# A change to a kernel

A Trainium2 kernel in raw Bass. Each change is traced through the code before it is run; then its result is given, and at the end why.

## The inputs

From the reference program:

~~~python
kernel_name = 'mk_prb_d1_jaxref_r8_f8fe02'
_drawn_inputs = setup_inputs
def setup_inputs(seed: int=0):
    np.random.seed(seed)
    _w = jnp.asarray
    def _L0_attn_setup():
        import jax, jax.numpy as jnp
        import numpy as np
        B, N, D = (2, 1024, 128)
        H = 16
        HD = D // H
        EPS = 1e-06
        def _feature_map(a):
            return jax.nn.elu(a) + 1.0
        key = jax.random.key(seed)
        ks = jax.random.split(key, 5)
        scale = 1.0 / np.sqrt(D)
        return {'x': jax.random.normal(ks[0], (B, N, D), dtype=jnp.float32), 'Wq': jax.random.normal(ks[1], (D, D), dtype=jnp.float32) * scale, 'Wk': jax.random.normal(ks[2], (D, D), dtype=jnp.float32) * scale, 'Wv': jax.random.normal(ks[3], (D, D), dtype=jnp.float32) * scale, 'Wo': jax.random.normal(ks[4], (D, D), dtype=jnp.float32) * scale}
    _L0_attn_in = _L0_attn_setup()
    def _L0_ffn_setup():
        import jax, jax.numpy as jnp
        import numpy as np
        E, D, F = (8, 128, 512)
        B, S = (4, 256)
        def _layernorm(x, g, b, eps=1e-05):
            mu = jnp.mean(x, axis=-1, keepdims=True)
            var = jnp.var(x, axis=-1, keepdims=True)
            return (x - mu) * jax.lax.rsqrt(var + eps) * g + b
        key = jax.random.key(seed)
        ks = jax.random.split(key, 5)
        return {'input_features': jax.random.normal(ks[0], (B, S, D), jnp.float32), 'centroids': jax.random.normal(ks[1], (E, D), jnp.float32) * 0.1, 'ln_g': jnp.ones((E, D), jnp.float32), 'ln_b': jnp.zeros((E, D), jnp.float32), 'w1': jax.random.normal(ks[2], (E, F, D), jnp.float32) * (1.0 / np.sqrt(D).astype(np.float32)), 'b1': jnp.zeros((E, F), jnp.float32), 'w2': jax.random.normal(ks[3], (E, D, F), jnp.float32) * (1.0 / np.sqrt(F).astype(np.float32)), 'b2': jnp.zeros((E, D), jnp.float32)}
    _L0_ffn_in = _L0_ffn_setup()
    _d = {'L0_attn_x': _L0_attn_in['x'], 'L0_attn_Wq': _L0_attn_in['Wq'], 'L0_attn_Wk': _L0_attn_in['Wk'], 'L0_attn_Wv': _L0_attn_in['Wv'], 'L0_attn_Wo': _L0_attn_in['Wo'], 'L0_ffn_centroids': _L0_ffn_in['centroids'], 'L0_ffn_ln_g': _L0_ffn_in['ln_g'], 'L0_ffn_ln_b': _L0_ffn_in['ln_b'], 'L0_ffn_w1': _L0_ffn_in['w1'], 'L0_ffn_b1': _L0_ffn_in['b1'], 'L0_ffn_w2': _L0_ffn_in['w2'], 'L0_ffn_b2': _L0_ffn_in['b2']}
    _x0 = _d['L0_attn_x']
    _d['L0_attn_x'] = jax.random.normal(jax.random.fold_in(jax.random.key(seed), 1), (16, 256, 128), dtype=_x0.dtype)
    del _x0
    return _d
def setup_inputs(seed=0):
    import zlib
    import numpy as np
    out = dict(_drawn_inputs(seed))
    spreads = {'L0_ffn_ln_g': (1.0, 0.2),
     'L0_ffn_ln_b': (0.0, 0.276),
     'L0_ffn_b1': (0.0, 0.284),
     'L0_ffn_b2': (0.0, 0.1)}
    factors = {'L0_attn_Wq': 7.135, 'L0_attn_Wk': 3.773}
    for name, (base, spread) in spreads.items():
        noise = np.random.default_rng([zlib.crc32(name.encode()), seed]).standard_normal(out[name].shape)
        drawn = base * np.exp(spread * noise) if base else spread * noise
        out[name] = jnp.asarray(drawn.astype(out[name].dtype))
    for name, factor in factors.items():
        out[name] = (out[name] * factor).astype(out[name].dtype)
    return out
~~~

## The kernel

This version passes the check below. Parts that the changes do not touch are left out, as marked.

~~~python
import concourse.bass as bass
from concourse import mybir
from contextlib import ExitStack
def linear_attention_and_routed_experts(
    nc, x_dram, wq_dram, wk_dram, wv_dram, wo_dram, cent_dram, g_dram, b_dram, w1_dram, b1_dram, w2_dram, b2_dram, out_dram,
):
    f32, bf16, f16, i32 = mybir.dt.float32, mybir.dt.bfloat16, mybir.dt.float16, mybir.dt.int32
    ALU = mybir.AluOpType
    ACT = mybir.ActivationFunctionType
    AX = mybir.AxisListType
    P = 128
    NB, NS, D = x_dram.shape
    NTOK = NB * NS
    NT = NTOK // P
    TB = NS // P
    _, FC, E = b1_dram.shape
    F = FC * P
    H = 16
    HD = D // H
    KVW = D + H
    NSTEP = NT + E - 1
    ZW = D + 4
    ZB = ZW + D
    AT_C, AT_ALPHA = D, D + 1
    EPS_LN, EPS_ATT = 1e-5, 1e-6
    CHUNK = (0, 8, 20, 32)
    NCH = len(CHUNK) - 1
    FILLED = 9
    LANE_PARTS = 4
    TC = 12
    XG = 4
    TG = 4
    XN_POOL = 1
    CHOOSE = (0, 16, 28, 32)
    STORES = 4
    NG = NT // TG
    LAG = 1
    V_BANKS = 3
    K_BANKS = 4
    TOKENS_AT = 9
    VALUES_FIRST = 12
    KV_PER_BANK = 3
    AHEAD = 4
    W1_RING = 8
    PARTS = 4
    TH = NT // PARTS
    PER_WORD = 3
    SCALE_LAG = 2
    EARLY = 20
    UNSCATTERED = 24
    LOOK = 3
    ZT_RING = 3
    FFN_AT = NB
    PIECES = 8
    TP = NT // PIECES
    TO_TILES = 1.5 * P * 2.0 ** 23
    WORDS = NSTEP // PER_WORD
# ... lines 58 to 60 left out
    z_dram = nc.dram_tensor("z_rows", (NTOK, ZW), f32, kind="Internal").ap()
    z_t = z_dram.rearrange("(b p j) d -> p b j d", p=P, j=TB)
    zb_dram = nc.dram_tensor("z_base_rows", (NTOK, ZB), f32, kind="Internal").ap()
# ... lines 64 to 66 left out
    with ctx:
        def sb(name, shape, dt=f32):
            return ctx.enter_context(nc.sbuf_tensor(name, shape, dt))
        def sem(name):
            return ctx.enter_context(nc.semaphore(name))
        bank = [ctx.enter_context(nc.psum_tensor(f"bank{i}", [P, 512], f32)) for i in range(8)]
        RANKS, TOKENS, KV = 7, 7, (5, 6, 4, 5, 6, 4)
        ZT, HT = 0, 5
        wq, wk, wo = (sb(n, [P, D]) for n in ("wq", "wk", "wo"))
        cent_wv = sb("cent_wv", [P, E + D])
# ... lines 77 to 80 left out
        ident = sb("ident", [P, P])
        head_mask = sb("head_mask", [P, KVW])
        before = sb("before", [P, P], bf16)
# ... lines 84 to 99 left out
        xnT = sb("xnT", [P, NT * P])
        stats = sb("stats", [P, NT, 6])
        ms_a, ms_b = sb("ms_a", [P, 3, TC]), sb("ms_b", [P, TC])
        mean, var, var_half = (sb(n, [P, NT]) for n in ("mean", "var", "var_half"))
# ... lines 104 to 110 left out
        warm = sb("warm", [P, 1])
        aff_max = sb("aff_max", [P, NT])
        alpha_e = sb("alpha_e", [P, NT])
# ... lines 114 to 130 left out
        word_f, word = sb("word_f", [1, WORDS]), sb("word", [1, WORDS], i32)
        v_all = sb("v_all", [P, NT, E + KVW])
        feat_k = sb("feat_k", [P, NT, D])
        w1_now = feat_k
        kv_all = sb("kv_all", [P, NB, KVW])
        k_neg, k_exp = sb("k_neg", [P, 2, TB * P]), sb("k_exp", [P, K_BANKS, TB * P])
# ... lines 137 to 148 left out
        cent_wv_in, small_in, bias_in, attw_in, w2_in = (sem(n) for n in ("cent_wv_in", "small_in", "bias_in", "attw_in", "w2_in"))
# ... lines 150 to 160 left out
        xt_done, xnT_ready = sem("xt_done"), sem("xnT_ready")
        route, max_ready, sig_exp, chosen_ready, meta_ready = (
            sem(n) for n in ("route", "max_ready", "sig_exp", "chosen_ready", "meta_ready"))
        ranks_done, tok_done, index_ready, expert_ready = (sem(n) for n in ("ranks_done", "tok_done", "index_ready", "expert_ready"))
        lane_ready, tile_val_ready, own_ready = sem("lane_ready"), sem("tile_val_ready"), sem("own_ready")
        v_done, v_copied = sem("v_done"), sem("v_copied")
        k_done, k_neg_ready, k_exp_ready, k_summed, kv_done, kv_ready = (
            sem(n) for n in ("k_done", "k_neg_ready", "k_exp_ready", "k_summed", "kv_done", "kv_ready"))
        q_done, q_neg_ready, q_exp_ready, q_ready = (sem(n) for n in ("q_done", "q_neg_ready", "q_exp_ready", "q_ready"))
# ... lines 170 to 175 left out
        def chunk_of(t):
            return [t < end for end in CHUNK[1:]].index(True)
        def wait_for(eng, s, n):
            if n > 0:
                eng.wait_ge(s, n)
        def hidden_bank(s):
            return 3 - s % 2
        def y_bank(s):
            return 7 - s % 2
        def q_bank(b):
            return bank[1 if b % 2 else (3 if b else 0)]
        def num_bank(b):
            return bank[4 if b % 2 else 7]
        def out_bank(b):
            return bank[{NB - 3: 1, NB - 2: 4, NB - 1: 1}.get(b, 2 if b % 2 else 6)]
        def w1_place(s):
            return w1_now[:, s % W1_RING * FC:(s % W1_RING + 1) * FC, :]
        def one(v, i):
            return v[:, bass.ds(i, 1), 0:D].rearrange("p a d -> p (a d)")
        class Steps:
            def __init__(self, eng):
                self.eng, self.loaded = eng, {}
            def word(self, s):
                w = s // PER_WORD
                if w not in self.loaded:
                    self.loaded[w] = self.eng.value_load(word[0:1, w:w + 1], min_val=0, max_val=256 ** PER_WORD - 1)
                return self.loaded[w], 8 * (s % PER_WORD)
            def expert(self, s):
                v, at = self.word(s)
                return (v >> at) & 7 if at else v & 7
            def tile(self, s):
                v, at = self.word(s)
                return (v >> (at + 3)) & 31
        @block.sync
        def _(sp):
            def load_x(first_t, last_t):
                pairs = slice(first_t // TB, last_t // TB)
                return sp.dma_start(x[:, first_t:last_t, :].rearrange("p (b j) d -> p b j d", j=TB), x_t[:, pairs, :, :])
            for i in range(NT // XG):
                load_x(i * XG, (i + 1) * XG).then_inc(x_in[i], 16)
            for dst, src in ((wk, wk_dram), (wq, wq_dram), (wo, wo_dram)):
                sp.dma_start(dst[:, :], src).then_inc(attw_in, 16)
            for dst, src in ((ln_g, g_dram), (ln_b, b_dram)):
                sp.dma_start(dst[:, :], src).then_inc(small_in, 16)
            sp.dma_start(b1[:, :, :], b1_dram).then_inc(bias_in, 16)
            sp.dma_start(b2[:, :], b2_dram.rearrange("e d -> (e d)").partition_broadcast(P)).then_inc(bias_in, 16)
            sp.dma_start(w2[:, :], w2_dram).then_inc(w2_in, 16)
            sp.wait_ge(aug_ready, 2)
            sp.wait_ge(meta_ready, 2)
            sp.wait_ge(xn_by_pool, NG)
            sp.wait_ge(xn_by_dve, NG)
            for c in range(STORES):
                pairs = slice(c * NB // STORES, (c + 1) * NB // STORES)
                part = slice(c * NT // STORES, (c + 1) * NT // STORES)
                sp.dma_start(z_t[:, pairs, :, :], xn[:, part, :].rearrange("p (b j) d -> p b j d", j=TB)).then_inc(z_out, 16)
            for j in range(TB):
                for c in range(STORES):
                    sp.dma_start(zb_t[:, c * NB // STORES:(c + 1) * NB // STORES, j, 0:ZW],
                                 xn[:, c * NT // STORES + j:(c + 1) * NT // STORES:TB, :]).then_inc(zx_out, 16)
            def fetch_w1(s):
                e = steps.expert(s)
                wait_for(sp, h_done, s - W1_RING + 1)
                sp.dma_start(w1_place(s).rearrange("p c d -> p (c d)"), w1_dram[:, bass.ds(e * F, F)]).then_inc(w1_in[s % W1_RING], 16)
            def store_base(c):
                part = slice(c * TP, (c + 1) * TP)
                sp.wait_ge(base_ready, (c + 1) * TP // TB)
                sp.dma_start(out_t[:, c * TP // TB:(c + 1) * TP // TB, :, :],
                             x[:, part, :].rearrange("p (b j) d -> p b j d", j=TB)).then_inc(base_out, 16)
                for j in range(TB):
                    sp.dma_start(zb_t[:, c * TP // TB:(c + 1) * TP // TB, j, ZW:ZB],
                                 x[:, c * TP + j:(c + 1) * TP:TB, :]).then_inc(zb_out, 16)
            sp.wait_ge(expert_ready, 1)
            sp.wait_ge(kv_done, NB)
            steps = Steps(sp)
            for s in range(W1_RING):
                fetch_w1(s)
            for c in range(PIECES):
                store_base(c)
            for s in range(W1_RING, NSTEP):
                fetch_w1(s)
            sp.wait_ge(base_out, 16 * PIECES)
            sp.wait_ge(y_out, 16 * NT)
# ... lines 258 to 294 left out
            def normalise(gr):
                pool.wait_ge(rstd_ready, chunk_of(gr * TG) + 1)
                for t in range((gr + 1) * TG - XN_POOL, (gr + 1) * TG):
                    last = g.tensor_scalar(xn[:, t, 0:D], x[:, t, :], mean[:, t:t + 1], rstd[:, t:t + 1], ALU.subtract, ALU.mult)
                last.then_inc(xn_by_pool, 1)
# ... lines 300 to 308 left out
            def scale(t):
                pool.wait_ge(gather_in[t % AHEAD], 16 * (t // AHEAD + 1))
                g.tensor_scalar(scaled[:, t, :], rows[:, t, 0:D], rows[:, t, AT_C:AT_C + 1], None, ALU.mult).then_inc(scaled_ready, 1)
# ... lines 312 to 345 left out
        def _(act):
            a = nc.scalar
            def sqrt_of(c):
                part = slice(CHUNK[c], CHUNK[c + 1])
                act.wait_ge(var_ready, c + 1)
                a.activation(std[:, part], var[:, part], ACT.Sqrt, bias=eps_ln[:, 0:1]).then_inc(std_ready, 1)
            def sqrt_of_second():
                act.wait_ge(var_2_ready, 1)
                a.activation(std_2[:, :], var_2[:, :], ACT.Sqrt).then_inc(std_2_ready, 1)
            def copy_xnT(gr):
                act.wait_ge(xt_done, gr + 1)
                a.activation(xnT[:, gr * TG * P:(gr + 1) * TG * P], bank[gr % 2][:, :], ACT.Copy).then_inc(xnT_ready, 1)
            def expand_lanes(q):
                some = slice(q * P // LANE_PARTS, (q + 1) * P // LANE_PARTS)
                a.activation(lane_neg[:, some, :], lane_row[:, some].unsqueeze(2).to_broadcast([P, P // LANE_PARTS, NT]), ACT.Copy)\
                 .then_inc(lane_full, 1)
            def copy_v(b):
                act.wait_ge(v_done, b + 1)
                a.activation(v_all[:, TB * b:TB * (b + 1), 0:E + D],
                             bank[2 + b % V_BANKS][:, 0:TB * (E + D)].rearrange("p (j d) -> p j d", j=TB), ACT.Copy).then_inc(v_copied, 1)
            act.dma_start(cent_wv[:, 0:E], cent_dram).then_inc(cent_wv_in, 16)
            act.dma_start(cent_wv[:, E:E + D], wv_dram).then_inc(cent_wv_in, 16)
            act.wait_ge(rows_ready, 1)
            a.activation(warm[:, :], lane_row[:, 0:1], ACT.Sqrt)
            expand_lanes(0)
            act.wait_ge(eps_ready, 1)
            sqrt_of(0)
            expand_lanes(1)
            expand_lanes(2)
            copy_xnT(0)
            copy_xnT(1)
            sqrt_of(1)
            copy_v(0)
            copy_v(1)
            expand_lanes(3)
            for gr in range(2, NG + LAG):
                if gr < NG:
                    copy_xnT(gr)
                if gr == 2:
                    sqrt_of(2)
                    sqrt_of_second()
                    a.activation(warm[:, :], mean[:, 0:1], ACT.Exp, scale=0.0)
                for j in range(TG // TB):
                    copy_v((gr - LAG) * TG // TB + j)
            act.wait_ge(max_ready, len(CHOOSE) - 1)
            a.activation(alpha_e[:, :], aff_max[:, :], ACT.Exp, scale=-1.0).then_inc(sig_exp, 1)
            def exp_of_k(b):
                part, neg = b % K_BANKS, b % 2
                act.wait_ge(k_done, b + 1)
                wait_for(act, k_summed, b - K_BANKS + 1)
                a.activation(k_neg[:, neg, :], bank[part][:, 0:TB * P], ACT.Relu, scale=-1.0).then_inc(k_neg_ready, 1)
                a.activation(feat_k[:, TB * b:TB * (b + 1), :].rearrange("p j d -> p (j d)"), bank[part][:, 0:TB * P], ACT.Relu)
                act.wait_ge(k_neg_ready, b + 1)
                a.activation(k_exp[:, part, :], k_neg[:, neg, :], ACT.Exp, scale=-1.0).then_inc(k_exp_ready, 1)
            for b in range(NB):
                exp_of_k(b)
            def exp_of_q(b, par):
                act.wait_ge(q_done, b + 1)
                wait_for(act, q_ready, b - 1)
                a.activation(q_neg[:, par, :], q_bank(b)[:, 0:TB * P], ACT.Relu, scale=-1.0).then_inc(q_neg_ready, 1)
                act.wait_ge(q_neg_ready, b + 1)
                a.activation(q_exp[:, par, :], q_neg[:, par, :], ACT.Exp, scale=-1.0).then_inc(q_exp_ready, 1)
            def denominators(b):
                act.wait_ge(num_done, b + 1)
                wait_for(act, rden_ready, b)
                nd = num_bank(b)[:, 0:TB * KVW].rearrange("p (j c) -> p j c", j=TB)
                a.activation(den[:, :, :], nd[:, :, D:KVW], ACT.Copy, bias=EPS_ATT).then_inc(den_ready, 1)
            def copy_headsT(b, par):
                act.wait_ge(ht_done, b + 1)
                a.activation(headsT[:, par, :], bank[HT][:, 0:TB * P], ACT.Copy).then_inc(ht_copied, 1)
            def hidden(s, par, e):
                act.wait_ge(h_done, s + 1)
                for c in range(FC):
                    last = a.activation(hT[:, par, c * P:(c + 1) * P], bank[hidden_bank(s)][:, c * P:(c + 1) * P], ACT.Relu,
                                        bias=b1[:, c, bass.ds(e, 1)])
                last.then_inc(h_ready, 1)
            def copy_rowsT(t):
                if t == 0:
                    act.wait_ge(zx_out, 16 * STORES * TB)
                act.wait_ge(turn_done, t + 1)
                a.activation(rowsT[:, t, 0:D], bank[ZT][:, 0:P], ACT.Copy).then_inc(rowsT_ready, 1)
            act.wait_ge(k_summed, NB - 2)
            act.wait_ge(bias_in, 16 * 2)
            act.wait_ge(expert_ready, 1)
            steps = Steps(act)
            exp_of_q(0, 0)
            exp_of_q(1, 1)
            for j in range(1, FFN_AT + NSTEP):
                s = j - FFN_AT
                if j - 1 < NB:
                    denominators(j - 1)
                if j + 1 < NB:
                    exp_of_q(j + 1, (j + 1) % 2)
                if 0 <= s + LOOK < NT:
                    copy_rowsT(s + LOOK)
                if s >= 0:
                    hidden(s, s % 2, steps.expert(s))
                if 0 <= j - 2 < NB:
# ... lines 444 to 447 left out
        def _(pe):
            t_ = nc.tensor
            pe.wait_ge(ident_ready, 1)
            def transpose_x(gr):
                pe.wait_ge(xn_by_dve, gr + 1)
                pe.wait_ge(xn_by_pool, gr + 1)
                wait_for(pe, xnT_ready, gr - 1)
                for j in range(TG):
                    last = t_.transpose(bank[gr % 2][:, j * P:(j + 1) * P], xn[:, gr * TG + j, 0:D], ident[:, :])
                last.then_inc(xt_done, 1)
            def values(b):
                pe.wait_ge(xnT_ready, TB * b // TG + 1)
                wait_for(pe, v_copied, b - V_BANKS + 1)
                for j in range(TB):
                    t = TB * b + j
                    last = t_.matmul(bank[2 + b % V_BANKS][:, j * (E + D):(j + 1) * (E + D)], xnT[:, t * P:(t + 1) * P], cent_wv[:, :],
                                     start=True, stop=True)
                last.then_inc(v_done, 1)
            for gr in range(NG):
                transpose_x(gr)
                if gr == LAG:
                    pe.wait_ge(cent_wv_in, 16 * 2)
                for b in range((gr - LAG) * TG // TB, (gr - LAG + 1) * TG // TB):
                    if b >= 0:
                        values(b)
            for b in range((NG - LAG) * TG // TB, NB):
                values(b)
            def ranks():
                pe.wait_ge(const_ready, 6)
                pe.wait_ge(chosen_ready, 1)
                hot = chosen[:, :, :].rearrange("p e t -> p (e t)")
                t_.matmul(bank[RANKS][:, 0:E * NT], before[:, :], hot, start=True, stop=True)
                t_.matmul(bank[RANKS][:, E * NT:2 * E * NT], ones[:, :], hot, start=True, stop=True).then_inc(ranks_done, 1)
            def tokens():
                pe.wait_ge(tile_val_ready, 1)
                for t in range(NT):
                    if t % TH == 0:
                        pe.wait_ge(lane_ready, t // TH + 1)
                    last = t_.matmul(bank[TOKENS][:, 0:NT], lane_hot[:, :, t], tile_val[:, :, t],
                                     start=(t == 0), stop=(t == NT - 1))
                last.then_inc(tok_done, 1)
            def project_k(b):
                pe.wait_ge(xnT_ready, NG)
                wait_for(pe, k_exp_ready, b - K_BANKS + 1)
                if 2 <= b < K_BANKS:
                    pe.wait_ge(v_copied, NB)
                for j in range(TB):
                    t = TB * b + j
                    last = t_.matmul(bank[b % K_BANKS][:, j * P:(j + 1) * P], xnT[:, t * P:(t + 1) * P], wk[:, :], start=True, stop=True)
                last.then_inc(k_done, 1)
            def keys_values(b):
                pe.wait_ge(k_summed, b + 1)
                wait_for(pe, kv_ready, (b // KV_PER_BANK - len(KV) // 2 + 1) * KV_PER_BANK)
                at = b % KV_PER_BANK * KVW
                for j in range(TB):
                    last = t_.matmul(bank[KV[b // KV_PER_BANK]][:, at:at + KVW], feat_k[:, TB * b + j, :], v_all[:, TB * b + j, E:E + KVW],
                                     start=(j == 0), stop=(j == TB - 1))
                last.then_inc(kv_done, 1)
            def project_q(b):
                if b <= 2:
                    pe.wait_ge(k_exp_ready, (NB - K_BANKS + 1, NB - K_BANKS + 2, NB)[b])
                wait_for(pe, q_ready, b - 1)
                t_.matmul(q_bank(b)[:, 0:TB * P], wq[:, :], xnT[:, b * (TB * P):(b + 1) * (TB * P)], start=True, stop=True)\
                  .then_inc(q_done, 1)
# ... lines 512 to 523 left out
            def turn_heads(b, par):
                pe.wait_ge(heads_ready, b + 1)
                wait_for(pe, ht_copied, b)
                for j in range(TB):
                    mm = t_.transpose(bank[HT][:, j * P:(j + 1) * P], heads[:, par, j, :], ident[:, :])
                mm.then_inc(ht_done, 1)
            def out_project(b, par):
                pe.wait_ge(ht_copied, b + 1)
                wait_for(pe, base_ready, b - 1)
                if b == NB - 2:
                    pe.wait_ge(heads_ready, NB)
                for j in range(TB):
                    mm = t_.matmul(out_bank(b)[:, j * D:(j + 1) * D], headsT[:, par, j * P:(j + 1) * P], wo[:, :],
                                   start=True, stop=True)
                mm.then_inc(att_done, 1)
# ... lines 539 to 545 left out
            def hidden(s, par):
                pe.wait_ge(zt_ready, s + 1)
                pe.wait_ge(w1_in[s % W1_RING], 16 * (s // W1_RING + 1))
                if s == 1:
                    pe.wait_ge(base_ready, NB - 4)
                for c in range(FC):
                    last = t_.matmul(bank[hidden_bank(s)][:, c * P:(c + 1) * P], w1_now[:, s % W1_RING * FC + c, :], zT[:, s % ZT_RING, :],
                                     start=True, stop=True)
                last.then_inc(h_done, 1)
            def second(s, par, e):
                pe.wait_ge(h_ready, s + 1)
                wait_for(pe, y_own_ready, s - 1)
                if s == 0:
                    pe.wait_ge(heads_ready, NB - 1)
                if s == 1:
                    pe.wait_ge(base_ready, NB - 3)
                for c in range(FC):
                    last = t_.matmul(bank[y_bank(s)][:, 0:D], hT[:, par, c * P:(c + 1) * P],
                                     w2[:, bass.ds(e * (FC * D) + c * D, D)], start=(c == 0), stop=(c == FC - 1))
                last.then_inc(y_done, 1)
            pe.wait_ge(attw_in, 16 * 3)
            pe.wait_ge(aug_ready, 1)
            for b in range(K_BANKS):
                project_k(b)
            ranks()
            for b in range(TOKENS_AT + 1):
                project_k(b + K_BANKS)
                keys_values(b)
            for b in range(TOKENS_AT + 1 + K_BANKS, NB):
                project_k(b)
# ... lines 576 to 585 left out
            for j in range(1, FFN_AT + NSTEP + 1):
# ... lines 587 to 594 left out
                    hidden(s, s % 2)
                if 0 <= j - 2 < NB:
                    turn_heads(j - 2, j % 2)
                if s >= 1:
                    second(s - 1, (s - 1) % 2, steps.expert(s - 1))
                if 0 <= j - 3 < NB:
                    out_project(j - 3, (j - 3) % 2)
        @block.vector
        def _(dve):
            v_ = nc.vector
            def statistics():
                for t in range(NT):
                    if t % XG == 0:
                        dve.wait_ge(x_in[t // XG], 16)
                    ins = v_.bn_stats(stats[:, t, :], x[:, t, :])
                    if t + 1 in CHUNK:
                        ins.then_inc(stat_done, 1)
                    yield
            chained = [0]
            def step(ins, filling):
                chained[0] += 1
                ins.then_inc(chain, 1)
                next(filling, None)
                dve.wait_ge(chain, chained[0])
            def moments(c, filling):
                part = slice(CHUNK[c], CHUNK[c + 1])
                n = CHUNK[c + 1] - CHUNK[c]
                st = stats[:, part, :]
                dve.wait_ge(stat_done, c + 1)
                v_.tensor_tensor(ms_a[:, 0, 0:n], st[:, :, 1], st[:, :, 4], ALU.add)
                v_.tensor_tensor(ms_a[:, 1, 0:n], st[:, :, 1], st[:, :, 4], ALU.subtract)
                step(v_.tensor_tensor(ms_a[:, 2, 0:n], st[:, :, 2], st[:, :, 5], ALU.add), filling)
                v_.tensor_scalar(mean[:, part], ms_a[:, 0, 0:n], 0.5, None, ALU.mult)
                step(v_.scalar_tensor_tensor(ms_b[:, 0:n], ms_a[:, 1, 0:n], 0.25, ms_a[:, 1, 0:n], ALU.mult, ALU.mult), filling)
                v_.scalar_tensor_tensor(var[:, part], ms_a[:, 2, 0:n], 1.0 / D, ms_b[:, 0:n], ALU.mult, ALU.add).then_inc(var_ready, 1)
            def rsqrts(c, filling):
                part = slice(CHUNK[c], CHUNK[c + 1])
                n = CHUNK[c + 1] - CHUNK[c]
                next(filling, None)
                next(filling, None)
                dve.wait_ge(var_ready, c + 1)
                v_.tensor_scalar(var_half[:, part], var[:, part], -0.5, -0.5 * EPS_LN, ALU.mult, ALU.add)
                next(filling, None)
                dve.wait_ge(std_ready, c + 1)
                step(v_.reciprocal(rough[:, part], std[:, part]), filling)
                step(v_.tensor_tensor(nw_a[:, 0:n], rough[:, part], rough[:, part], ALU.mult), filling)
                step(v_.tensor_tensor(nw_b[:, 0:n], nw_a[:, 0:n], var_half[:, part], ALU.mult), filling)
                v_.scalar_tensor_tensor(rstd[:, part], nw_b[:, 0:n], 1.5, rough[:, part], ALU.add, ALU.mult).then_inc(rstd_ready, 1)
                next(filling, None)
                dve.wait_ge(rstd_ready, c + 1)
            def normalise(c):
                for t in range(CHUNK[c], CHUNK[c + 1]):
                    if t % TG < TG - XN_POOL:
                        ins = v_.tensor_scalar(xn[:, t, 0:D], x[:, t, :], mean[:, t:t + 1], rstd[:, t:t + 1], ALU.subtract, ALU.mult)
                        if t % TG == TG - XN_POOL - 1:
                            ins.then_inc(xn_by_dve, 1)
                        yield
            def finish(work):
                for _ in work:
                    pass
# ... lines 655 to 657 left out
            def some(work, n):
                for _ in range(n):
                    next(work)
            seen = statistics()
            some(seen, CHUNK[1])
            moments(0, seen)
            rsqrts(0, seen)
            finish(normalise(0))
            some(seen, CHUNK[2] - CHUNK[1] - FILLED)
            moments(1, seen)
            rsqrts(1, seen)
            rows_1 = normalise(1)
            some(rows_1, TG - XN_POOL)
            finish(seen)
            moments(2, rows_1)
            next(rows_1)
            dve.wait_ge(var_ready, NCH)
            v_.tensor_scalar(var_2[:, :], var[:, :], 1.0 + EPS_LN, EPS_LN * EPS_LN, ALU.mult, ALU.add).then_inc(var_2_ready, 1)
            rsqrts(2, rows_1)
            finish(rows_1)
            finish(normalise(2))
            def second_norm():
                dve.wait_ge(var_2_ready, 1)
                v_.tensor_scalar(var_2_half[:, :], var_2[:, :], -0.5, None, ALU.mult)
                v_.scalar_tensor_tensor(spread[:, :], var[:, :], EPS_LN, rstd[:, :], ALU.add, ALU.mult)
                dve.wait_ge(std_2_ready, 1)
                step(v_.reciprocal(rough_2[:, :], std_2[:, :]), nothing)
                step(v_.tensor_tensor(sq_2[:, :], rough_2[:, :], rough_2[:, :], ALU.mult), nothing)
                step(v_.tensor_tensor(nw_2[:, :], sq_2[:, :], var_2_half[:, :], ALU.mult), nothing)
                step(v_.scalar_tensor_tensor(rstd_2[:, :], nw_2[:, :], 1.5, rough_2[:, :], ALU.add, ALU.mult), nothing)
                v_.tensor_tensor(xn[:, :, AT_C], spread[:, :], rstd_2[:, :], ALU.mult).then_inc(meta_ready, 1)
            steps_done = [0]
            def then(ins):
                steps_done[0] += 1
                ins.then_inc(route, 1)
                dve.wait_ge(route, steps_done[0])
            ahead = upto[:, 0:E * NT].rearrange("p (e t) -> p e t", e=E)
            rank_p = bank[RANKS][:, 0:E * NT].rearrange("p (e t) -> p e t", e=E)
            def choose(c):
                part = slice(CHOOSE[c], CHOOSE[c + 1])
                n = CHOOSE[c + 1] - CHOOSE[c]
                aff = v_all[:, part, 0:E]
                dve.wait_ge(v_copied, CHOOSE[c + 1] // TB)
                v_.tensor_reduce(aff_max[:, part], aff, AX.X, ALU.max).then_inc(max_ready, 1)
                dve.wait_ge(max_ready, c + 1)
                if c == 0:
                    dve.wait_ge(const_ready, 4)
                then(v_.tensor_tensor(rt_a[:, :, part], aff.rearrange("p t e -> p e t"),
                                      aff_max[:, part].unsqueeze(1).to_broadcast([P, E, n]), ALU.is_equal))
                then(v_.tensor_tensor(rt_b[:, :, part], rt_a[:, :, part], rank_e[:, :, part], ALU.mult))
                then(v_.tensor_reduce(first[:, part], rt_b[:, :, part].rearrange("p e t -> p t e"), AX.X, ALU.max))
                last = v_.tensor_tensor(chosen[:, :, part], rank_e[:, :, part], first[:, part].unsqueeze(1).to_broadcast([P, E, n]), ALU.is_equal)
                if c == len(CHOOSE) - 2:
                    last.then_inc(chosen_ready, 1)
            def weights():
                dve.wait_ge(sig_exp, 1)
                then(v_.tensor_scalar(alpha_1[:, :], alpha_e[:, :], 1.0, None, ALU.add))
                v_.reciprocal(xn[:, :, AT_ALPHA:AT_ALPHA + 1], alpha_1[:, :].unsqueeze(2)).then_inc(meta_ready, 1)
            def positions():
                dve.wait_ge(ranks_done, 1)
                total_p = bank[RANKS][:, E * NT:2 * E * NT]
                then(v_.tensor_tensor_scan(upto[:, 1:], ones_f[:, :], total_p, 0.0, ALU.mult, ALU.add))
                then(v_.tensor_tensor(rt_b[:, :, :], ahead, rank_p, ALU.add))
                then(v_.tensor_tensor(rt_a[:, :, :], rt_b[:, :, :], chosen[:, :, :], ALU.mult))
                then(v_.tensor_reduce(pos[:, :], rt_a[:, :, :].rearrange("p e t -> p t e"), AX.X, ALU.add))
                then(v_.tensor_scalar(pos_up[:, :], pos[:, :], -(P - 1) / 2.0, TO_TILES, ALU.add, ALU.add))
                v_.tensor_scalar(hi[:, :], pos_up[:, :], -TO_TILES, None, ALU.add)
                then(v_.scalar_tensor_tensor(lo_neg[:, :], pos_up[:, :], -TO_TILES, pos[:, :], ALU.add, ALU.subtract))
            def hot_tiles():
                dve.wait_ge(starts_full, 2)
                then(v_.tensor_tensor(tile_hot[:, :, :], tile_start[:, :, :], hi[:, :].unsqueeze(1).to_broadcast([P, NT, NT]), ALU.is_equal))
                v_.tensor_tensor(tile_val[:, :, :], tile_hot[:, :, :], token_half[:, :].unsqueeze(1).to_broadcast([P, NT, NT]), ALU.mult)\
                  .then_inc(tile_val_ready, 1)
            def hot_lanes(h):
                dve.wait_ge(lane_full, LANE_PARTS)
                part = slice(h * TH, (h + 1) * TH)
                v_.tensor_tensor(lane_hot[:, :, part], lane_neg[:, :, part], lo_neg[:, part].unsqueeze(1).to_broadcast([P, P, TH]),
                                 ALU.is_equal).then_inc(lane_ready, 1)
            def slot_tokens():
                dve.wait_ge(tok_done, 1)
                v_.tensor_scalar(token_at[:, :], bank[TOKENS][:, 0:NT], float(NTOK // 2), None, ALU.add).then_inc(index_ready, 1)
            def staircase():
                dve.wait_ge(const_ready, 14)
                then(v_.tensor_scalar(starts[:, :], upto[:, NT:(E - 1) * NT + 1:NT], float(NTOK - 1), None, ALU.min))
                then(v_.tensor_tensor(past[:, :, :], reach[:, :, :], starts[:, :].unsqueeze(1).to_broadcast([P, NSTEP, E - 1]), ALU.is_gt))
                v_.tensor_reduce(ex_f[:, :], past[:, :, :], AX.X, ALU.add).then_inc(own_ready, 1)
            def words():
                dve.wait_ge(own_ready, 1)
# ... lines 746 to 749 left out
                then(v_.tensor_reduce(word_f[:, :], code_p[:, :].rearrange("p (w j) -> p w j", j=PER_WORD), AX.X, ALU.add))
                v_.tensor_copy(word[:, :], word_f[:, :]).then_inc(expert_ready, 1)
            def owners():
                then(v_.scalar_tensor_tensor(row_pos[:, :], ex_f[:, :], -float(P), step_pos[:, :], ALU.mult, ALU.add))
                then(v_.tensor_tensor(past[:, :, :], row_pos[:, :].unsqueeze(2).to_broadcast([P, NSTEP, E - 1]),
                                      upto[:, NT:(E - 1) * NT + 1:NT].unsqueeze(1).to_broadcast([P, NSTEP, E - 1]), ALU.is_ge))
                then(v_.tensor_reduce(row_ex[:, :], past[:, :, :], AX.X, ALU.add))
                v_.tensor_tensor(own[:, :], row_ex[:, :], ex_f[:, :], ALU.is_equal).then_inc(own_ready, 1)
            choose(0)
            second_norm()
            for c in range(1, len(CHOOSE) - 2):
                choose(c)
            dve.wait_ge(const_ready, 8)
            v_.tensor_copy(token_half[:, :], token_no[:, :]).then_inc(starts_full, 1)
            choose(len(CHOOSE) - 2)
            weights()
            positions()
            hot_tiles()
# ... lines 768 to 784 left out
            def scale(t):
                dve.wait_ge(gather_in[t % AHEAD], 16 * (t // AHEAD + 1))
                dve.wait_ge(turn_done, t - EARLY + 1)
                v_.tensor_scalar(scaled[:, t % EARLY, :], rows[:, t, 0:D], rows[:, t, AT_C:AT_C + 1], None, ALU.mult).then_inc(scaled_late, 1)
            def add_base(t):
                v_.tensor_tensor(rows[:, t, 0:D], rows[:, t, 0:D], rows[:, t, ZW:ZB], ALU.add).then_inc(late_ready, 1)
# ... lines 791 to 806 left out
            def add_attention(b):
                dve.wait_ge(att_done, b + 1)
                two = x[:, b * TB:(b + 1) * TB, :]
                v_.tensor_tensor(two, out_bank(b)[:, 0:TB * D].rearrange("p (j d) -> p j d", j=TB), two, ALU.add).then_inc(base_ready, 1)
# ... lines 811 to 836 left out
            for j in range(1, FFN_AT + NSTEP + 2):
                s = j - FFN_AT
                if s >= 2:
                    result(s - 2, s % 2, steps.expert(s - 2), steps.tile(s - 2))
                if -2 <= s < 0:
                    turned(s + 2, steps.expert(s + 2), steps.tile(s + 2))
# ... lines 843 to 846 left out
                if s >= 2:
                    accumulate(s - 2, s % 2, steps.tile(s - 2))
                if 2 <= s + 2 < NSTEP:
                    turned(s + 2, steps.expert(s + 2), steps.tile(s + 2))
                if EARLY <= s + LOOK + 2 < NT:
                    scale(s + LOOK + 2)
                    add_base(s + LOOK + 2)
                if 0 <= j - 3 < NB:
                    add_attention(j - 3)
                if s == 1:
                    owners()
                    dve.wait_ge(own_ready, 2)
                if 0 <= s + 3 < NSTEP:
                    steps.word(s + 3)
def kernel(L0_attn_x, L0_attn_Wq, L0_attn_Wk, L0_attn_Wv, L0_attn_Wo, L0_ffn_centroids, L0_ffn_ln_g, L0_ffn_ln_b,
           L0_ffn_w1, L0_ffn_b1, L0_ffn_w2, L0_ffn_b2):
    import numpy as np
    import concourse.bacc as bacc
    from concourse.bass_utils import run_bass_kernel_spmd
    P = 128
    x = np.ascontiguousarray(L0_attn_x)
    w1, b1, w2 = (np.asarray(v) for v in (L0_ffn_w1, L0_ffn_b1, L0_ffn_w2))
    E, F, D = w1.shape
    C = F // P
    laid = {
        "x": x,
        "wqT": np.asarray(L0_attn_Wq).T, "wkT": np.asarray(L0_attn_Wk).T,
        "wvT": np.asarray(L0_attn_Wv).T, "woT": np.asarray(L0_attn_Wo).T,
        "centT": np.asarray(L0_ffn_centroids).T, "gT": np.asarray(L0_ffn_ln_g).T, "bT": np.asarray(L0_ffn_ln_b).T,
        "w1T": w1.transpose(2, 0, 1).reshape(D, E * F),
        "b1T": b1.reshape(E, C, P).transpose(2, 1, 0),
        "w2T": w2.reshape(E, D, C, P).transpose(3, 0, 2, 1).reshape(P, E * C * D),
        "b2": np.asarray(L0_ffn_b2),
    }
    nc = bacc.Bacc("TRN2", target_bir_lowering=False, num_devices=1)
    arrays, args = {}, []
    for name, a in laid.items():
        a = np.ascontiguousarray(a)
        arrays["in_" + name] = a
        args.append(nc.dram_tensor("in_" + name, a.shape, mybir.dt.from_np(a.dtype), kind="ExternalInput").ap())
    args.append(nc.dram_tensor("out", x.shape, mybir.dt.from_np(x.dtype), kind="ExternalOutput").ap())
    linear_attention_and_routed_experts(nc, *args)
    r = run_bass_kernel_spmd(nc, [arrays], core_ids=[0])
    return r.results[0]["out"]
~~~

## The check

Each version is built for the chip and then run in the instruction-level simulator with its race detector on. The run must end, and the outputs must be finite and agree with the reference within bounds. A version can fail by a data race, a semaphore race, a deadlock, NaN or inf, wrong values, a read of memory that it has not written, or a refusal by the build. The simulator fills memory that was never written with NaN and refuses most reads of bytes that still belong to an earlier tile.

## Change 1, to the kernel above

~~~diff
--- before.py
+++ after.py
@@ -31,12 +31,16 @@
     XG = 4
     TG = 4
     XN_POOL = 1
-    CHOOSE = (0, 16, 28, 32)
+    CHOOSE = (0, 16, 32)
+    V_BY_DVE = (11, 13, 15)
+    WORDS_AT = 10
     STORES = 4
     NG = NT // TG
     LAG = 1
     V_BANKS = 3
     K_BANKS = 4
+    K_EARLY = 2
+    WAKING = 16
     TOKENS_AT = 9
     VALUES_FIRST = 12
     KV_PER_BANK = 3
@@ -47,7 +51,7 @@
     PER_WORD = 3
     SCALE_LAG = 2
     EARLY = 20
-    UNSCATTERED = 24
+    UNSCATTERED = 27
     LOOK = 3
     ZT_RING = 3
     FFN_AT = NB
@@ -163,7 +167,7 @@
             sem(n) for n in ("route", "max_ready", "sig_exp", "chosen_ready", "meta_ready"))
         ranks_done, tok_done, index_ready, expert_ready = (sem(n) for n in ("ranks_done", "tok_done", "index_ready", "expert_ready"))
         lane_ready, tile_val_ready, own_ready = sem("lane_ready"), sem("tile_val_ready"), sem("own_ready")
-        v_done, v_copied = sem("v_done"), sem("v_copied")
+        v_done, v_copied, v_by_dve = sem("v_done"), sem("v_copied"), sem("v_by_dve")
         k_done, k_neg_ready, k_exp_ready, k_summed, kv_done, kv_ready = (
             sem(n) for n in ("k_done", "k_neg_ready", "k_exp_ready", "k_summed", "kv_done", "kv_ready"))
         q_done, q_neg_ready, q_exp_ready, q_ready = (sem(n) for n in ("q_done", "q_neg_ready", "q_exp_ready", "q_ready"))
@@ -178,10 +182,24 @@
         def wait_for(eng, s, n):
             if n > 0:
                 eng.wait_ge(s, n)
+        def values_up_to(eng, b):
+            by_dve = [n <= b for n in V_BY_DVE].count(True)
+            wait_for(eng, v_copied, b + 1 - by_dve)
+            wait_for(eng, v_by_dve, by_dve)
+        def values_of(eng, b):
+            by_dve = [n <= b for n in V_BY_DVE].count(True)
+            if b in V_BY_DVE:
+                eng.wait_ge(v_by_dve, by_dve)
+            else:
+                eng.wait_ge(v_copied, b + 1 - by_dve)
         def hidden_bank(s):
             return 3 - s % 2
         def y_bank(s):
             return 7 - s % 2
+        def v_bank(b):
+            return bank[4 - b % V_BANKS]
+        def k_bank(b):
+            return bank[5 + b if b < K_EARLY else b % K_BANKS]
         def q_bank(b):
             return bank[1 if b % 2 else (3 if b else 0)]
         def num_bank(b):
@@ -362,42 +380,45 @@
             def copy_v(b):
                 act.wait_ge(v_done, b + 1)
                 a.activation(v_all[:, TB * b:TB * (b + 1), 0:E + D],
-                             bank[2 + b % V_BANKS][:, 0:TB * (E + D)].rearrange("p (j d) -> p j d", j=TB), ACT.Copy).then_inc(v_copied, 1)
-            act.dma_start(cent_wv[:, 0:E], cent_dram).then_inc(cent_wv_in, 16)
-            act.dma_start(cent_wv[:, E:E + D], wv_dram).then_inc(cent_wv_in, 16)
+                             v_bank(b)[:, 0:TB * (E + D)].rearrange("p (j d) -> p j d", j=TB), ACT.Copy).then_inc(v_copied, 1)
             act.wait_ge(rows_ready, 1)
             a.activation(warm[:, :], lane_row[:, 0:1], ACT.Sqrt)
             expand_lanes(0)
+            act.dma_start(cent_wv[:, 0:E], cent_dram).then_inc(cent_wv_in, 16)
+            act.dma_start(cent_wv[:, E:E + D], wv_dram).then_inc(cent_wv_in, 16)
+            expand_lanes(1)
+            expand_lanes(2)
             act.wait_ge(eps_ready, 1)
             sqrt_of(0)
-            expand_lanes(1)
-            expand_lanes(2)
+            expand_lanes(3)
             copy_xnT(0)
             copy_xnT(1)
             sqrt_of(1)
             copy_v(0)
             copy_v(1)
-            expand_lanes(3)
             for gr in range(2, NG + LAG):
                 if gr < NG:
                     copy_xnT(gr)
-                if gr == 2:
-                    sqrt_of(2)
-                    sqrt_of_second()
-                    a.activation(warm[:, :], mean[:, 0:1], ACT.Exp, scale=0.0)
                 for j in range(TG // TB):
-                    copy_v((gr - LAG) * TG // TB + j)
-            act.wait_ge(max_ready, len(CHOOSE) - 1)
-            a.activation(alpha_e[:, :], aff_max[:, :], ACT.Exp, scale=-1.0).then_inc(sig_exp, 1)
+                    b = (gr - LAG) * TG // TB + j
+                    if b not in V_BY_DVE:
+                        copy_v(b)
+                    if b == 2:
+                        sqrt_of(2)
+                        sqrt_of_second()
+            a.activation(warm[:, :], mean[:, 0:1], ACT.Exp, scale=0.0)
             def exp_of_k(b):
                 part, neg = b % K_BANKS, b % 2
                 act.wait_ge(k_done, b + 1)
                 wait_for(act, k_summed, b - K_BANKS + 1)
-                a.activation(k_neg[:, neg, :], bank[part][:, 0:TB * P], ACT.Relu, scale=-1.0).then_inc(k_neg_ready, 1)
-                a.activation(feat_k[:, TB * b:TB * (b + 1), :].rearrange("p j d -> p (j d)"), bank[part][:, 0:TB * P], ACT.Relu)
+                a.activation(k_neg[:, neg, :], k_bank(b)[:, 0:TB * P], ACT.Relu, scale=-1.0).then_inc(k_neg_ready, 1)
+                a.activation(feat_k[:, TB * b:TB * (b + 1), :].rearrange("p j d -> p (j d)"), k_bank(b)[:, 0:TB * P], ACT.Relu)
                 act.wait_ge(k_neg_ready, b + 1)
                 a.activation(k_exp[:, part, :], k_neg[:, neg, :], ACT.Exp, scale=-1.0).then_inc(k_exp_ready, 1)
-            for b in range(NB):
+            exp_of_k(0)
+            act.wait_ge(max_ready, len(CHOOSE) - 1)
+            a.activation(alpha_e[:, :], aff_max[:, :], ACT.Exp, scale=-1.0).then_inc(sig_exp, 1)
+            for b in range(1, NB):
                 exp_of_k(b)
             def exp_of_q(b, par):
                 act.wait_ge(q_done, b + 1)
@@ -432,12 +453,14 @@
             exp_of_q(1, 1)
             for j in range(1, FFN_AT + NSTEP):
                 s = j - FFN_AT
+                if 0 <= s + LOOK < NT:
+                    copy_rowsT(s + LOOK)
                 if j - 1 < NB:
                     denominators(j - 1)
                 if j + 1 < NB:
                     exp_of_q(j + 1, (j + 1) % 2)
-                if 0 <= s + LOOK < NT:
-                    copy_rowsT(s + LOOK)
+                if j == WORDS_AT:
+                    steps.word(0)
                 if s >= 0:
                     hidden(s, s % 2, steps.expert(s))
                 if 0 <= j - 2 < NB:
@@ -448,6 +471,8 @@
         def _(pe):
             t_ = nc.tensor
             pe.wait_ge(ident_ready, 1)
+            for _ in range(WAKING):
+                t_.matmul(v_bank(0)[:, 0:P], ident[:, :], ident[:, :], start=True, stop=True)
             def transpose_x(gr):
                 pe.wait_ge(xn_by_dve, gr + 1)
                 pe.wait_ge(xn_by_pool, gr + 1)
@@ -457,12 +482,23 @@
                 last.then_inc(xt_done, 1)
             def values(b):
                 pe.wait_ge(xnT_ready, TB * b // TG + 1)
-                wait_for(pe, v_copied, b - V_BANKS + 1)
+                if b >= V_BANKS:
+                    values_of(pe, b - V_BANKS)
                 for j in range(TB):
                     t = TB * b + j
-                    last = t_.matmul(bank[2 + b % V_BANKS][:, j * (E + D):(j + 1) * (E + D)], xnT[:, t * P:(t + 1) * P], cent_wv[:, :],
+                    last = t_.matmul(v_bank(b)[:, j * (E + D):(j + 1) * (E + D)], xnT[:, t * P:(t + 1) * P], cent_wv[:, :],
                                      start=True, stop=True)
                 last.then_inc(v_done, 1)
+            def project_k(b):
+                pe.wait_ge(xnT_ready, 1 if b < K_EARLY else NG)
+                if b >= K_EARLY + K_BANKS:
+                    pe.wait_ge(k_exp_ready, b - K_BANKS + 1)
+                if K_EARLY <= b < K_BANKS:
+                    values_of(pe, NB - 2 if b == 2 else NB - 3)
+                for j in range(TB):
+                    t = TB * b + j
+                    last = t_.matmul(k_bank(b)[:, j * P:(j + 1) * P], xnT[:, t * P:(t + 1) * P], wk[:, :], start=True, stop=True)
+                last.then_inc(k_done, 1)
             for gr in range(NG):
                 transpose_x(gr)
                 if gr == LAG:
@@ -470,6 +506,10 @@
                 for b in range((gr - LAG) * TG // TB, (gr - LAG + 1) * TG // TB):
                     if b >= 0:
                         values(b)
+                if gr == LAG:
+                    pe.wait_ge(attw_in, 16 * 3)
+                    for b in range(K_EARLY):
+                        project_k(b)
             for b in range((NG - LAG) * TG // TB, NB):
                 values(b)
             def ranks():
@@ -486,17 +526,10 @@
                     last = t_.matmul(bank[TOKENS][:, 0:NT], lane_hot[:, :, t], tile_val[:, :, t],
                                      start=(t == 0), stop=(t == NT - 1))
                 last.then_inc(tok_done, 1)
-            def project_k(b):
-                pe.wait_ge(xnT_ready, NG)
-                wait_for(pe, k_exp_ready, b - K_BANKS + 1)
-                if 2 <= b < K_BANKS:
-                    pe.wait_ge(v_copied, NB)
-                for j in range(TB):
-                    t = TB * b + j
-                    last = t_.matmul(bank[b % K_BANKS][:, j * P:(j + 1) * P], xnT[:, t * P:(t + 1) * P], wk[:, :], start=True, stop=True)
-                last.then_inc(k_done, 1)
             def keys_values(b):
                 pe.wait_ge(k_summed, b + 1)
+                if b == 0:
+                    values_up_to(pe, NB - 1)
                 wait_for(pe, kv_ready, (b // KV_PER_BANK - len(KV) // 2 + 1) * KV_PER_BANK)
                 at = b % KV_PER_BANK * KVW
                 for j in range(TB):
@@ -563,13 +596,13 @@
                     last = t_.matmul(bank[y_bank(s)][:, 0:D], hT[:, par, c * P:(c + 1) * P],
                                      w2[:, bass.ds(e * (FC * D) + c * D, D)], start=(c == 0), stop=(c == FC - 1))
                 last.then_inc(y_done, 1)
-            pe.wait_ge(attw_in, 16 * 3)
             pe.wait_ge(aug_ready, 1)
-            for b in range(K_BANKS):
+            for b in range(K_EARLY, K_EARLY + K_BANKS):
                 project_k(b)
             ranks()
             for b in range(TOKENS_AT + 1):
-                project_k(b + K_BANKS)
+                if b >= K_EARLY:
+                    project_k(b + K_BANKS)
                 keys_values(b)
             for b in range(TOKENS_AT + 1 + K_BANKS, NB):
                 project_k(b)
@@ -595,10 +628,12 @@
                     hidden(s, s % 2)
                 if 0 <= j - 2 < NB:
                     turn_heads(j - 2, j % 2)
+                if 0 <= j - 3 < NB:
+                    out_project(j - 3, (j - 3) % 2)
+                if j == WORDS_AT:
+                    steps.word(0)
                 if s >= 1:
                     second(s - 1, (s - 1) % 2, steps.expert(s - 1))
-                if 0 <= j - 3 < NB:
-                    out_project(j - 3, (j - 3) % 2)
         @block.vector
         def _(dve):
             v_ = nc.vector
@@ -616,14 +651,14 @@
                 ins.then_inc(chain, 1)
                 next(filling, None)
                 dve.wait_ge(chain, chained[0])
-            def moments(c, filling):
+            def moments(c, filling, until_there):
                 part = slice(CHUNK[c], CHUNK[c + 1])
                 n = CHUNK[c + 1] - CHUNK[c]
                 st = stats[:, part, :]
                 dve.wait_ge(stat_done, c + 1)
                 v_.tensor_tensor(ms_a[:, 0, 0:n], st[:, :, 1], st[:, :, 4], ALU.add)
                 v_.tensor_tensor(ms_a[:, 1, 0:n], st[:, :, 1], st[:, :, 4], ALU.subtract)
-                step(v_.tensor_tensor(ms_a[:, 2, 0:n], st[:, :, 2], st[:, :, 5], ALU.add), filling)
+                step(v_.tensor_tensor(ms_a[:, 2, 0:n], st[:, :, 2], st[:, :, 5], ALU.add), until_there)
                 v_.tensor_scalar(mean[:, part], ms_a[:, 0, 0:n], 0.5, None, ALU.mult)
                 step(v_.scalar_tensor_tensor(ms_b[:, 0:n], ms_a[:, 1, 0:n], 0.25, ms_a[:, 1, 0:n], ALU.mult, ALU.mult), filling)
                 v_.scalar_tensor_tensor(var[:, part], ms_a[:, 2, 0:n], 1.0 / D, ms_b[:, 0:n], ALU.mult, ALU.add).then_inc(var_ready, 1)
@@ -660,16 +695,16 @@
                     next(work)
             seen = statistics()
             some(seen, CHUNK[1])
-            moments(0, seen)
+            moments(0, seen, nothing)
             rsqrts(0, seen)
             finish(normalise(0))
             some(seen, CHUNK[2] - CHUNK[1] - FILLED)
-            moments(1, seen)
+            moments(1, seen, seen)
             rsqrts(1, seen)
             rows_1 = normalise(1)
             some(rows_1, TG - XN_POOL)
             finish(seen)
-            moments(2, rows_1)
+            moments(2, rows_1, rows_1)
             next(rows_1)
             dve.wait_ge(var_ready, NCH)
             v_.tensor_scalar(var_2[:, :], var[:, :], 1.0 + EPS_LN, EPS_LN * EPS_LN, ALU.mult, ALU.add).then_inc(var_2_ready, 1)
@@ -697,7 +732,7 @@
                 part = slice(CHOOSE[c], CHOOSE[c + 1])
                 n = CHOOSE[c + 1] - CHOOSE[c]
                 aff = v_all[:, part, 0:E]
-                dve.wait_ge(v_copied, CHOOSE[c + 1] // TB)
+                values_up_to(dve, CHOOSE[c + 1] // TB - 1)
                 v_.tensor_reduce(aff_max[:, part], aff, AX.X, ALU.max).then_inc(max_ready, 1)
                 dve.wait_ge(max_ready, c + 1)
                 if c == 0:
@@ -755,13 +790,19 @@
                                       upto[:, NT:(E - 1) * NT + 1:NT].unsqueeze(1).to_broadcast([P, NSTEP, E - 1]), ALU.is_ge))
                 then(v_.tensor_reduce(row_ex[:, :], past[:, :, :], AX.X, ALU.add))
                 v_.tensor_tensor(own[:, :], row_ex[:, :], ex_f[:, :], ALU.is_equal).then_inc(own_ready, 1)
+            def copy_v(b):
+                dve.wait_ge(v_done, b + 1)
+                v_.tensor_copy(v_all[:, TB * b:TB * (b + 1), 0:E + D],
+                               v_bank(b)[:, 0:TB * (E + D)].rearrange("p (j d) -> p j d", j=TB)).then_inc(v_by_dve, 1)
             choose(0)
+            copy_v(V_BY_DVE[0])
             second_norm()
-            for c in range(1, len(CHOOSE) - 2):
+            for b in V_BY_DVE[1:]:
+                copy_v(b)
+            for c in range(1, len(CHOOSE) - 1):
                 choose(c)
             dve.wait_ge(const_ready, 8)
             v_.tensor_copy(token_half[:, :], token_no[:, :]).then_inc(starts_full, 1)
-            choose(len(CHOOSE) - 2)
             weights()
             positions()
             hot_tiles()
@@ -851,11 +892,13 @@
                 if EARLY <= s + LOOK + 2 < NT:
                     scale(s + LOOK + 2)
                     add_base(s + LOOK + 2)
-                if 0 <= j - 3 < NB:
-                    add_attention(j - 3)
+                if j == WORDS_AT:
+                    steps.word(0)
                 if s == 1:
                     owners()
                     dve.wait_ge(own_ready, 2)
+                if 0 <= j - 3 < NB:
+                    add_attention(j - 3)
                 if 0 <= s + 3 < NSTEP:
                     steps.word(s + 3)
 def kernel(L0_attn_x, L0_attn_Wq, L0_attn_Wk, L0_attn_Wv, L0_attn_Wo, L0_ffn_centroids, L0_ffn_ln_g, L0_ffn_ln_b,
~~~

### Trace

1. The diff, in its order, with NB=16, NT=32, TB=2, TG=4, NG=8, CHUNK=(0,8,20,32).
   - Constants: CHOOSE loses a chunk. V_BY_DVE, WORDS_AT, K_EARLY and WAKING are new. UNSCATTERED goes from 24 to 27. FILLED stays 9.
   - Semaphore `v_by_dve`; helpers `values_up_to`, `values_of`, `v_bank` (banks 4,3,2) and `k_bank` (5,6, then b%4).
   - ACT: cent_wv DMAs, lane expansion, square roots and the Exp warm-up move. Value blocks 11, 13, 15 are skipped. `exp_of_k(0)` precedes alpha_e. `copy_rowsT` moves first, and an early `steps.word(0)` is added.
   - PE: 16 waking matmuls into bank 4; `project_k(0)` and `project_k(1)` run early into banks 5 and 6; the `attw_in` wait moves; `out_project` goes before `second`.
   - DVE: `moments` takes a third argument `until_there`; `copy_v` for three blocks; `choose` is regrouped; `add_attention` moves later.

2. CHOOSE. `choose(0)` covers tiles 0..15 and `choose(1)` covers 16..31. `max_ready` reaches 2, which equals `len(CHOOSE) - 1`. `chosen_ready` is raised when c == 0+1 == len-2. `const_ready` 8 is still awaited before `token_half` is written. This closes.

3. Value counts. ACT copies 0..10, 12, 14, so 13 in all; DVE copies three. `values_of(12)` waits for v_copied 13-1=12, the 12th ACT copy. `values_of(14)` waits for 13. `values_of(11)` waits for v_by_dve 1. `values_up_to(15)` waits for 13 and 3. For `choose(0)`, `values_up_to(7)` waits for v_copied 8. All reachable, with correct owners.

4. PSUM banks. Do the K projections meet live values? `project_k(2)` writes bank 2, whose last value block is 14 (14%3=2), and waits `values_of(pe, 14)`. `project_k(3)` writes bank 3, last block 13, and waits for 13. Blocks 4 and 5 use banks 0 and 1 after xnT_ready 8, so both transposes are copied. `project_k(6)` waits k_exp_ready 3, block 2 consumed. Bank 5 is reused by `keys_values(0)` after k_summed 1, bank 6 by `keys_values(3)` after k_summed 4, and bank 4 by `keys_values(6)` after all values are copied. The waking matmuls and `values(0)` both write bank 4 from TensorE, where the Trainium skill's PSUM page says writes land in issue order; `ident_ready` is awaited first. The banks hold.

5. Early K. `project_k(0)` and `(1)` read tiles 0..3, all in transpose group 0, so xnT_ready 1 covers them. wk is covered by attw_in 48, issued by SP without waits on PE. The K list is 0,1; 2..5; 6..13; 14,15: complete and in order.

6. DVE `copy_v` reads PSUM and writes fp32 into SBUF, a legal pair. Tiles 22,23 for block 11 come from v_done 12, which PE can reach: `values(11)` waits only for block 8, an ACT copy. `values(14)` needs DVE's block 11, which DVE issues after `choose(0)`, needing only blocks 0..7. No cycle there.

7. DVE `moments`. Who executes the bn_stats instructions, and how many have been issued at each `stat_done` wait? `statistics()` issues one per `next`, and raises `stat_done` where `t + 1 in CHUNK`, at t=7, t=19 and t=31.
   - `some(seen, CHUNK[1])` takes 8: t=0..7. stat_done can reach 1.
   - Before the change, `moments(0, seen)` took 2 through its two `step` calls. `rsqrts(0, seen)` takes 2, then 1 before the std wait, then 3 in steps, then 1 at the end: 7. The sum is 9, which is FILLED.
   - Then `some(seen, CHUNK[2] - CHUNK[1] - FILLED)` takes 12-9=3. Total 8+9+3=20, so t=19 was issued before `moments(1, seen)`.

8. The same count after the change. `moments(0, seen, nothing)` gives `nothing` to the first `step`, so `next(filling, None)` there does not advance `seen`. The second `step` advances it once. `rsqrts(0, seen)` again takes 7. The fill is 8, not 9: t=8..15. FILLED remains 9, so `some` takes 3 more: t=16, 17, 18. Total 19.

9. Could something else issue t=19? `finish(normalise(0))` drains another generator. The line defining `nothing` is left out, but it stands before `seen = statistics()` in the function, and its use in `second_norm` is as an empty filler; it cannot name this generator instance. No other `next(seen)` stands between.

10. What follows. `moments(1, seen, seen)` starts with `dve.wait_ge(stat_done, c + 1)`, i.e. wait for 2. Only t=7 has raised it, so the value is 1. The instruction that raises it to 2 is bn_stats of tile 19, which the generator would issue at the first `step` inside this same `moments(1)`, after the wait in DVE's own queue. VectorE is strict FIFO, and the wait stands ahead of the increment, so DVE never passes it. The only printed increment of `stat_done` is in `statistics()`.

11. The rest of the machine then stops. rstd_ready stays 1, so xn for group 2 never arrives; PE stalls in `transpose_x(2)` at `xn_by_dve` 3, ACT stalls at `sqrt_of(1)` waiting var_ready 2, and Pool waits for rstd_ready 2. No timing choice alters this, since it is one queue's program order.

12. Remaining places, briefly.
   - `sqrt_of(2)` after `copy_v(2)` needs xn group 2, of which `some(rows_1, 3)` makes tiles 8,9,10 before DVE needs std_2; no cycle in that order.
   - `out_project` before `second` matters only at j=17 and 18: `out_project(14)` uses bank 4 and needs heads_ready 16, which `turn_heads(15)` there already needs; `out_project(15)` uses bank 1 after base_ready 14, from DVE's j=16. `second(0)` and `second(1)` use banks 7 and 6. DVE first needs `second(0)` in `result(0)` at j=18.
   - `add_attention` after `owners` keeps its waits; `owners` waits for nothing from PE.
   - `copy_rowsT(0)` at j=13 waits turn_done 1; the body of `turn_rows` and the lines using UNSCATTERED are left out, as is where PE and DVE create `steps`, so those are not judged.

13. Weighing. The value counts, banks and K order balance. The fill count does not: the chunk-1 wait on `stat_done` precedes, on one in-order queue, the only instruction able to satisfy it. It is met early, on every schedule, before any of the unseen places. The forecast is a deadlock, with DVE waiting on its own later bn_stats.

Verdict before the run: it deadlocks (chance of passing: 3 in 100).

### Result

The version deadlocked.

~~~text
DeadlockException: Deadlock detected!
simulate(): machine quiescent with 41 timeline(s) still parked — deadlock:
  core 0 I-2697: parked on SemWait { wait: SyncWait { sync_type: semaphore, id: 142, ant_name: Some("xn_by_dve"), wait_mode: sem_ge_imm, wait_value: Some(3), wait_reg: None }, receive_overhead_ns: 12 }
  core 0 I-4987: parked on SemWait { wait: SyncWait { sync_type: semaphore, id: 138, ant_name: Some("stat_done"), wait_mode: sem_ge_imm, wait_value: Some(2), wait_reg: None }, receive_overhead_ns: 7 }
[cut]
~~~

## Trying a fix

Steps 7 to 10 found this fault: I-4987 on `stat_done` 2 is the wait of step 10, and I-2697 on `xn_by_dve` 3 is PE's stall of step 11. The message is cut after those. A repair must issue tile 19 first; `FILLED` must match the eight fills.

~~~diff
--- before.py
+++ after.py
@@ -26,5 +26,5 @@
     CHUNK = (0, 8, 20, 32)
     NCH = len(CHUNK) - 1
-    FILLED = 9
+    FILLED = 8
     LANE_PARTS = 4
     TC = 12
~~~

`some` now takes 12 - 8 = 4 tiles, so 8 + 8 + 4 = 20 statistics stand before the wait for `stat_done` 2. The later nine fills take tiles 20 to 28, and `finish(seen)` takes the last three, so `stat_done` reaches 3. The patch keeps the empty filler and adds no buffer or semaphore. The remaining risk is a hidden second fault, chiefly in left-out lines that use `UNSCATTERED` or create `steps`; the printed counts balance. Chance of passing: 90 in 100.

The patched version passed the check.

The pass confirms that four tiles from `some` let `stat_done` reach 2. The patch cures the fault, adds no wait and keeps all eight fills that the change left; the one lost fill, at the first `step` of `moments(0, ...)`, was dropped by the change itself, and `some` now takes that tile. It was not run on a chip. "`FILLED` must match the eight fills" is too strong: passing `seen` to `moments(0, ...)` again would restore nine. That `nothing` is empty rests on a left-out line.

## Why change 1 failed

The deciding rule comes from the code: an increment that stands behind the wait for it, in one engine's program, cannot meet that wait. The Trainium skill's PSUM page calls the Vector queue strict FIFO, so a chip would hang too (not run). Before the change, `moments(0, seen)` advanced `seen` twice, so 8+9+3=20 tiles preceded the wait.

The trace in hindsight. The forecast was right. Steps 7, 8 and 10 decided it. The message confirms steps 10 and 11 in the DVE and PE waits; the ACT and Pool stalls of step 11 are not in the printed part.

Step 6 is false in "`values(11)` waits only for block 8": it also waits for `xnT_ready` 6, from `TB * b // TG + 1`. It is also false that `choose(0)` needs only blocks 0 to 7: it waits for `const_ready` 4 too. The groups that `values(11)` needs come from `xn` tiles which DVE normalises before its `copy_v(11)`, or which Pool normalises after a `rstd_ready` count that DVE raises before it, so they close no cycle.

Step 9 rested partly on the left-out definition of `nothing`. Step 12 left the body of `turn_rows`, the lines using `UNSCATTERED` and the creation of `steps` open; the patched version settles them for the check only.

To carry over. When a change alters which generator a filler call advances, recount every `next` up to each wait and compare the sum with the constant that assumes it, here `FILLED`. A wait whose increment comes only from a later instruction of the same in-order engine never ends.
